# A change to a kernel

A Trainium2 kernel in raw Bass. Each change is traced through the code before it is run; then its result is given, and at the end why.

## The inputs

From the reference program:

~~~python
kernel_name = 'mk_vit_tower_cls_d1_tok_img256_r4_bac19c'
~~~

The reference program's inputs, by name, type and shape:

~~~text
x: float32 [8, 64, 128, 64]
cls_tok: float32 [1, 1, 64]
L0_tok_W: float32 [64, 1152]
L0_attn_WQ: float32 [64, 64]
L0_attn_WK: float32 [64, 64]
L0_attn_WV: float32 [64, 64]
L0_ffn_Wr: float32 [64, 8]
L0_ffn_br: float32 [8]
L0_ffn_W1: float32 [8, 64, 64]
L0_ffn_b1: float32 [8, 64]
L0_ffn_g1: float32 [8, 64]
L0_ffn_be1: float32 [8, 64]
L0_ffn_m1: float32 [8, 64]
L0_ffn_v1: float32 [8, 64]
L0_ffn_W2: float32 [8, 64, 64]
L0_ffn_b2: float32 [8, 64]
L0_ffn_g2: float32 [8, 64]
L0_ffn_be2: float32 [8, 64]
L0_ffn_m2: float32 [8, 64]
L0_ffn_v2: float32 [8, 64]
L0_ffn_Wo: float32 [8, 64, 64]
L0_ffn_bo: float32 [8, 64]
~~~

## The kernel

This version passes the check below. Parts that the changes do not touch are left out, as marked.

~~~python
from contextlib import ExitStack
import numpy as np
import concourse.bass as bass
from concourse import mybir
F32 = mybir.dt.float32
F32R = mybir.dt.float32r
ALU = mybir.AluOpType
ACT = mybir.ActivationFunctionType
AX = mybir.AxisListType.X
NB, C, T, V = 8, 64, 128, 64
D = 64
NTOK = 16
PATCH = 16
STEP = 8
S = V * NTOK
NT = S // 128
NF = PATCH // 2 + 1
NRI = 2 * NF
NANG = 34
PADF = (0, 1, 3, 5, 7)
NEXP, NPAIR = 8, 4
CH = 512
QG = 4
SCALE = 1.0 / np.sqrt(D)
EPS_SUM = 1e-9
EPS_LN = 1e-5
EPS_BN = 1e-3
def dft_table():
    circle = np.exp(-2j * np.pi * np.arange(PATCH) / PATCH) / np.sqrt(PATCH)
    circle = np.where(np.abs(circle.real) < 1e-9, 0.0, circle.real) + 1j * np.where(np.abs(circle.imag) < 1e-9, 0.0, circle.imag)
    turns = [circle[a % PATCH] for a in range(NANG)]
    pads = [sum(circle[(p * f) % PATCH] for p in range(STEP)) for f in PADF]
    co = np.array(turns + pads)
    out = np.zeros((128, NANG + len(PADF)))
    out[:64], out[64:] = co.real, co.imag
    return out.astype(np.float32)
def tower(nc, x, cls_tok, tok_W, WQ, WK, WV, Wr, br, W1, b1, g1, be1, m1, v1,
          W2, b2, g2, be2, m2, v2, Wo, bo, ident_in, dft_in, out):
    ctx = ExitStack()
    def sb(name, shape, dt=F32):
        return ctx.enter_context(nc.sbuf_tensor(name, shape, dt))
    def pb(name, shape, dt=F32):
        return ctx.enter_context(nc.psum_tensor(name, shape, dt))
    def sem(name):
        return ctx.enter_context(nc.semaphore(name))
    with ctx:
        XW = sb("XW", [128, NPAIR * (S + 128)])
        X1 = sb("X1", [128, 4096])
        X = [x_[:, 0:4096].rearrange("p (j r v) -> p j r v", j=16, r=4) for x_ in (XW, X1)]
        WB = XW[:, 0:4096].rearrange("p (e s) -> p e s", e=NEXP)
        Z = sb("Z", [128, S])
        Zv = Z[:, 0:CH].rearrange("p (v n) -> p v n", n=NTOK)
        H = sb("H", [128, NB, NT * D])
# ... lines 54 to 57 left out
        pick = sb("pick", [128, NPAIR, 2, D])
        bo2 = sb("bo2", [64, 2, D])
# ... lines 60 to 63 left out
        G = [sb(f"G{i}", [128, S]) for i in range(2)]
        EP = sb("EP", [128, 3, S])
        PT = [sb(f"PT{g}", [128, 4 * (g + 1), CH]) for g in range(2)]
        UT = sb("UT", [128, CH])
# ... lines 68 to 82 left out
        WVT = sb("WVT", [128, D])
# ... lines 84 to 93 left out
        Wof = sb("Wof", [128, NEXP, D])
        c2sel = sb("c2sel", [64, NEXP * 24])
# ... lines 96 to 133 left out
        wT = EPs[:, 0:CH]
# ... lines 135 to 140 left out
        Sp = [pb(f"Sp{i}", [128, 2 * CH]) for i in range(2)]
        PTp = [pb(f"PTp{i}", [128, CH]) for i in range(2)]
        MM = pb("MM", [128, 2 * CH])
        M0, M1 = MM[:, 0:CH], MM[:, CH:2 * CH]
        L1p = [[Sp[i][:, CH * c:CH * c + CH] for c in range(2)] for i in range(2)]
        L2p = [[PTp[0][:, :], PTp[1][:, :]], L1p[0]]
        yP = [[M0, M1], L1p[1]]
        Q0, Q1 = L1p[1]
# ... lines 149 to 174 left out
        l1_ready, h1_done, l2_ready, t_done = (
            sem(n) for n in "l1_ready h1_done l2_ready t_done".split())
# ... lines 177 to 180 left out
        once = {
            "pool_steps": """const_set const_set const_set const_set ag_z gwp_z bo_z wr_z u0_z pick_made pick_made c_var c_rstd bn_var bn_m bn_rstd bn_scale bn_ms bn_shift
                bn_c2z bn_diag bn_w2
                k_h1 k_h2 k_var k_rstd c_t""".split(),
            "act_steps": """c_sq a_copied a_copied a_copied a_copied bn_Tc c_e0Tc
                bn_row bn_neg bn_neg bn_c2 bn_c2 c_ag c_ag c_vecc c_vecc
                k_exp k_sq k_eTc q_cmc c_h1 c_h1 c_h1 c_h1 q_exp q_wTa q_wTc q_bcc q_bcc q_bcc q_bcc c_y""".split(),
            "dve_steps": """c_sum c_mean c_cent wef_done wef_done wef_done c_ss c_e0 c_w00p c_w00
                k_max k_max2 k_neg k_p0 k_tot k_rc k_a0 k_sum k_mean k_cent k_ss k_e2
                bn_bo q_lga c_m c_m q_lgb q_mx q_sub q_sum q_rc q_w q_w q_wc q_wTd q_wbc""".split(),
            "pe_steps": """a_ready bn_T c_e0T bn_rows c_vec k_r0T k_eT c_l1 q_lf c_l2 q_lg
                q_wT q_bc q_wb q_bc q_bc q_bc c_l3 c_tr""".split(),
        }
        pool_steps, act_steps, dve_steps, pe_steps = (sem(engine) for engine in once)
        def nth(step, n):
            engine, = (steps for steps in once.values() if step in steps)
            return [0, *(place + 1 for place, name in enumerate(engine) if name == step)][max(n, 0)]
        def up_to_last(batches):
            return min(batches, NB) if isinstance(batches, int) else batches
        def at(value):
            return max(value, 0) if isinstance(value, int) else value
        def bc(ap, n):
            return ap.unsqueeze(2).to_broadcast([ap.shape[0], ap.shape[1], n])
        def bct(ap, n):
            return ap.unsqueeze(1).to_broadcast([ap.shape[0], n, ap.shape[1]])
        def Hb(b, t0=0, n=NT):
            return H[:, bass.ds(b, 1), t0 * D:(t0 + n) * D].rearrange("p a (t d) -> p (a t) d", d=D)
        def chunks(t):
            if t < QG:
                return [(t, 0, t + 1)]
            return [(QG + 2 * (t - QG), 0, QG), (QG + 2 * (t - QG) + 1, QG, t - QG + 1)]
        NCH = 12
        def l2_bank(b, p):
            if (b, p) == (0, 1):
                return yP[0]
            return L2p[p % 2 if NPAIR * b + p >= NPAIR * (NB - 1) - 1 else 0]
        def place(t):
            return 2 * (t % QG) + t // QG
        block = ctx.enter_context(nc.Block())
        @block.sync
        def _(sp):
# ... lines 222 to 225 left out
            def load_first(b):
                src = x[b, :, :, :].rearrange("c (j h r) v -> c j h (r v)", h=2, r=4)
                for js, done in ((slice(0, 9), ld_xa[b]), (slice(9, 16), ld_x[b])):
                    for half in range(2):
                        sp.dma_start(X[b][64 * half:64 * half + 64, js, :, :].rearrange("p j r v -> p j (r v)"),
                                     src[:, js, half, :]).then_inc(done, 16)
            def load_x(b, q):
                sp.wait_ge(y_ready, at(b - 1))
                for half in range(2):
                    src = x[bass.ds(b, 1), :, :, :].rearrange("a c (j h r) v -> (a c) j h (r v)", h=2, r=4)
                    sp.dma_start(X[q][64 * half:64 * half + 64, :, :, :].rearrange("p j r v -> p j (r v)"),
                                 src[:, :, half, :]).then_inc(ld_x[q], 16)
# ... lines 238 to 245 left out
            for half in range(2):
                sp.dma_start(Wof[64 * half:64 * half + 64, :, :], Wo.rearrange("e h k -> h e k")).then_inc(ld_ffn, 16)
            sp.wait_ge(pool_steps, nth("wr_z", 1))
            for c in range(2):
                sp.dma_start(WrB[64 * c:64 * c + 64, NEXP * c:NEXP * c + NEXP], Wr).then_inc(ld_ffn, 16)
            for c in range(2):
                sp.dma_start(bo2[NEXP * c:NEXP * c + NEXP, c, :], bo).then_inc(ld_ffn, 16)
            sp.dma_start(brB[:, :], br.rearrange("(a e) -> a e", a=1).to_broadcast([128, NEXP])).then_inc(ld_ffn, 16)
            with sp.Fori(1, NB // 2) as j:
                load_x(2 * j, 0)
                load_x(2 * j + 1, 1)
            def store(k, b, c):
                sp.wait_ge(o_done, at(k + 1))
                dst = out[bass.ds(b, 1), 1 + CH * c:1 + CH * (c + 1), :].rearrange("a (t p) d -> p (a t) d", p=128)
                sp.dma_start(dst, O32[c][:, :, :]).then_inc(st_half[c], 16)
# ... lines 261 to 269 left out
        def _(pool):
# ... lines 271 to 276 left out
            pool.memset(gwp[:, :, :, :], 0.0).then_inc(pool_steps, 1)
            pool.memset(bo2[:, :, :], 0.0).then_inc(pool_steps, 1)
            pool.wait_ge(pool_steps, nth("bo_z", 1))
            pool.memset(WrB[:, :], 0.0).then_inc(pool_steps, 1)
# ... lines 281 to 291 left out
            pool.wait_ge(dve_steps, nth("c_ss", 1))
            pool.tensor_scalar(st[:, 2, 0:1], st[:, 1, 0:1], 1.0 / D, EPS_LN, ALU.mult, ALU.add).then_inc(pool_steps, 1)
            pool.wait_ge(pool_steps, nth("c_var", 1))
            pool.wait_ge(pool_steps, nth("const_set", 1))
            pool.tensor_tensor(st[:, 3, 0:1], st[:, 2, 0:1], half_m[:, 0:1], ALU.pow).then_inc(pool_steps, 1)
            pool.wait_ge(act_steps, nth("bn_Tc", 1))
            pool.tensor_scalar(bn[:, 1, :, :], bn[:, 1, :, :], 1.0, EPS_BN, ALU.mult, ALU.add).then_inc(pool_steps, 1)
            pool.tensor_tensor(bn[:, 2, :, :], bn[:, 2, :, :], bn[:, 3, :, :], ALU.subtract).then_inc(pool_steps, 1)
            pool.wait_ge(pool_steps, nth("bn_var", 1))
# ... lines 301 to 306 left out
            pool.wait_ge(pool_steps, nth("bn_ms", 1))
            pool.tensor_tensor(bn_c[:, :, :], bn[:, 2, :, :], bn[:, 4, :, :], ALU.add).then_inc(pool_steps, 1)
            pool.wait_ge(pool_steps, nth("bn_shift", 1))
            pool.memset(c2sel[:, :], 0.0).then_inc(pool_steps, 1)
            pool.wait_ge(pool_steps, nth("bn_c2z", 1))
            pool.tensor_tensor(dgs.rearrange("p (a n) -> p a n", a=NPAIR), bct(ident[:, :], NPAIR), bc(bn_s[:, 1, :], 128),
                               ALU.mult).then_inc(pool_steps, 1)
            def ln1_rstd(b):
                pool.wait_ge(n1_ss, at(b + 1))
                pool.sem_inc(passed_pool)
                pool.tensor_scalar(st[:, 2, :], st[:, 1, :], 1.0 / D, EPS_LN, ALU.mult, ALU.add).then_inc(n1_var, 1)
                pool.wait_ge(n1_var, at(b + 1))
                pool.sem_inc(passed_pool)
                pool.tensor_tensor(st[:, 3, :], st[:, 2, :], cst[:, 8:8 + NT], ALU.pow).then_inc(n1_rstd, 1)
            def tri(b, t):
                pool.wait_ge(exp_done, at(8 * b + t + 1))
                pool.sem_inc(passed_pool)
                blk_ = EP[:, t % 2, 128 * t:128 * t + 128]
                pool.affine_select(out=blk_, in_=blk_, compare_op=ALU.is_ge, fill=0.0, base=0,
                                   pattern=[[-1, 128]], channel_multiplier=1).then_inc(tri_done, 1)
# ... lines 327 to 339 left out
            def ln2_rstd(b):
                pool.wait_ge(n2_ss, at(b + 1))
                pool.sem_inc(passed_pool)
                pool.tensor_scalar(st2[:, 2, :], st2[:, 1, :], 1.0 / D, EPS_LN, ALU.mult, ALU.add).then_inc(n2_var, 1)
                pool.wait_ge(n2_var, at(b + 1))
                pool.sem_inc(passed_pool)
                pool.tensor_tensor(st2[:, 3, :], st2[:, 2, :], cst[:, 8:8 + NT], ALU.pow).then_inc(n2_rstd, 1)
            def feat_sum(b):
                pool.wait_ge(e2t_done, at(b + 1))
                pool.sem_inc(passed_pool)
                pool.wait_ge(facc_done, at(b + 1))
                pool.sem_inc(passed_pool)
                pool.tensor_tensor(facc[:, :, :], facc[:, :, :], E2T[:, bass.ds(b, 1), :], ALU.add).then_inc(facc_done, 1)
# ... lines 353 to 379 left out
            def class_h():
                pool.wait_ge(dve_steps, nth("k_a0", 1))
                pool.tensor_tensor(ccx[:, :], v0B[0:8, :], clsS[:, 6:7].to_broadcast([8, D]), ALU.mult).then_inc(pool_steps, 1)
                pool.wait_ge(pool_steps, nth("k_h1", 1))
                pool.tensor_tensor(h2c[:, :], ccx[:, :], c0B[0:8, :], ALU.add).then_inc(pool_steps, 1)
            def class_rstd():
                pool.wait_ge(dve_steps, nth("k_ss", 1))
                pool.tensor_scalar(clsS[:, 10:11], clsS[:, 9:10], 1.0 / D, EPS_LN, ALU.mult, ALU.add).then_inc(pool_steps, 1)
                pool.wait_ge(pool_steps, nth("k_var", 1))
                pool.tensor_tensor(clsS[:, 11:12], clsS[:, 10:11], cst[0:8, 8:9], ALU.pow).then_inc(pool_steps, 1)
# ... lines 390 to 397 left out
            def resid(b, c):
                hb = Hb(b, QG * c, QG)
                pool.tensor_tensor(hb, hb, wob[:, QG * c:QG * c + QG, :], ALU.add).then_inc(hw_done, 1)
# ... lines 401 to 409 left out
        def _(act):
            def copy(dst, src):
                return act.activation(dst, src, ACT.Copy)
# ... lines 413 to 428 left out
            def z_copy(b):
                act.wait_ge(y_ready, at(b + 1))
                act.wait_ge(zt_ready, at(b))
                copy(Zv, M0[:, :].rearrange("p (n v) -> p v n", n=NTOK)).then_inc(z_done, 1)
            def h_copy(b):
                act.wait_ge(zt_ready, at(b + 1))
                copy(Hb(b).rearrange("p (c i) d -> p c i d", c=2), M0[:, :].rearrange("p (i c d) -> p c i d", c=2, d=D))\
                    .then_inc(h_done, 1)
            def ln1_sq(b, q):
                act.wait_ge(n1_cent, at(b + 1))
                act.activation(sq[:, :, :], xc[:, :, :], ACT.Square).then_inc(n1_sq, 1)
            def et_copy(b, q):
                act.wait_ge(et_ready, at(b + 1))
                copy(eT[q][:, :], M1[:, :]).then_inc(et_done, 1)
            def sr_copy(b, q):
                act.wait_ge(sr_ready, at(b + 1))
                act.wait_ge(a0_done, at(2 * (b - 1)))
                copy(sr[q][:, :, :], PTp[1][:, 384:384 + 2 * NT].rearrange("p (t s) -> p t s", s=2)).then_inc(sr_done, 1)
            def g_copy(b, q):
                act.wait_ge(g_ready, at(b + 1))
                copy(G[q][:, CH:S], PTp[0][:, :]).then_inc(g1_done, 1)
                copy(G[q][:, 0:CH], M1[:, :]).then_inc(g0_done, 1)
            def expo(b, q, t):
                act.wait_ge(negm_done, at(8 * b + t + 1))
                act.wait_ge(p_done, at(8 * b + t - 1))
                n = 128 * (t + 1)
                act.activation(EP[:, t % 2, 0:n], Sp[t % 2][:, 0:n], ACT.Exp, bias=negm[q][:, t:t + 1],
                               scale=SCALE).then_inc(exp_done, 1)
            def pt_copy(b, t):
                for i, k0, n in chunks(t):
                    act.wait_ge(pt_ready, at(NCH * b + i + 1))
                    g, tq = t // QG, t % QG
                    if tq == 0:
                        act.wait_ge(u_ready, at(2 * (b - 1) + g + 1))
                    copy(PT[g][:, k0:k0 + n, 128 * tq:128 * tq + 128],
                         PTp[i % 2][:, 0:128 * n].rearrange("p (k q) -> p k q", q=128)).then_inc(pt_done, 1)
            def u_copy(b, g):
                act.wait_ge(u_ready, at(2 * b + g + 1))
                act.wait_ge(o_ready, at(2 * b + g - 1))
                if g == 0:
                    act.wait_ge(pool_steps, nth("u0_z", 1))
                    copy(U2[0][0:64, :], M1[0:64, :]).then_inc(u_done, 1)
                    copy(U2[0][64:128, 128:CH], M1[64:128, 128:CH]).then_inc(u_done, 1)
                else:
                    copy(U2[1][:, :], M1[:, :]).then_inc(u_done, 1)
            def class_exp(b, g):
                act.wait_ge(p0_arg, at(2 * b + g + 1))
                act.activation(pz[:, 1, :], pz[:, 0, :], ACT.Exp).then_inc(p0_exp, 1)
            def ln2_sq(b):
                act.wait_ge(n2_cent, at(b + 1))
                act.wait_ge(e2t_ready, at(b))
                act.activation(e232[:, :, :], xc2[:, :, :], ACT.Square).then_inc(n2_sq, 1)
            def e2t_copy(b):
                act.wait_ge(e2t_ready, at(b + 1))
                copy(E2T[:, bass.ds(b, 1), :], M1[:, :].unsqueeze(1)).then_inc(e2t_done, 1)
# ... lines 484 to 490 left out
            act.wait_ge(pe_steps, nth("bn_rows", 1))
            copy(s2B, Q0[:, 0:NPAIR * D]).then_inc(act_steps, 1)
            act.wait_ge(pool_steps, nth("bn_c2z", 1))
            for s, c2 in enumerate((Q0[:, 256:260], Q1[:, 256:260])):
                act.activation(negc2[:, s:NEXP:2], c2, ACT.Copy, scale=-1.0).then_inc(act_steps, 1)
            for s, c2 in enumerate((Q0[0:64, 256:260], Q1[0:64, 256:260])):
                copy(c2sel[:, 25 * s + 8::50], c2).then_inc(act_steps, 1)
            et_copy(0, 0)
            g_copy(0, 0)
            act.wait_ge(pe_steps, nth("c_vec", 1))
            act.wait_ge(pool_steps, nth("ag_z", 1))
            for c in range(2):
                copy(agT[64 * c:64 * c + 64, 2 * c:2 * c + 2], Q0[64 * c:64 * c + 64, 384:386]).then_inc(act_steps, 1)
            copy(ag[:, :, :], Q0[:, 0:2 * D].rearrange("p (a d) -> p a d", a=2)).then_inc(act_steps, 1)
            copy(v0B[:, :], Q0[:, 2 * D:3 * D]).then_inc(act_steps, 1)
            sr_copy(0, 0)
            z_copy(1)
            expo(0, 0, 0)
            h_copy(1)
            def body(b, q, first=False, last=False, y_next=True):
                for t in range(NT):
# ... lines 512 to 545 left out
                    if t == 3 and last:
                        act.wait_ge(dve_steps, nth("k_neg", 1))
                        act.activation(clsS[:, 3:4], clsS[:, 2:3], ACT.Exp).then_inc(act_steps, 1)
            def h1_pair(b, p):
                for c in range(2):
                    act.wait_ge(l1_ready, at(8 * b + 2 * p + c + 1))
                    act.wait_ge(l2_ready, at(8 * (b - 1) + 2 * p - 6))
                    act.activation(h1[b % 2][:, c, p, :], L1p[p % 2][c], ACT.Relu, bias=c1[:, p:p + 1],
                                   scale=s1[:, p:p + 1]).then_inc(h1_done, 1)
            body(0, 0, first=True)
            with act.Fori(0, NB // 2 - 2) as j:
# ... lines 557 to 561 left out
            b = NB - 1
            class_exp(b, 1)
            pt_copy(b, NT - 1)
            h1_pair(0, 0)
            h1_pair(0, 1)
            u_copy(b, 1)
            h1_pair(0, 2)
            h1_pair(0, 3)
            ln2_sq(b)
            act.wait_ge(dve_steps, nth("bn_bo", 1))
            copy(e2cT[:, :], M0[0:64, 128:136]).then_inc(act_steps, 1)
            copy(f64[:, :], M0[0:64, 144:272]).then_inc(act_steps, 1)
            h1_pair(1, 0)
            act.wait_ge(pe_steps, nth("c_l1", 1))
            for p in range(NPAIR):
                act.activation(h1c[:, p, :], M0[:, 352 + 8 * p:360 + 8 * p], ACT.Relu, bias=c1[:, p:p + 1],
                               scale=s1[:, p:p + 1]).then_inc(act_steps, 1)
            h1_pair(1, 1)
            e2t_copy(b)
            h1_pair(1, 2)
            act.wait_ge(dve_steps, nth("q_sub", 1))
            act.activation(gl9[:, :, :], gl9[:, :, :], ACT.Exp).then_inc(act_steps, 1)
            act.wait_ge(pe_steps, nth("q_wT", 1))
            copy(wT[:, 0:256], M0[:, 0:256]).then_inc(act_steps, 1)
            copy(wTc[:, :], M0[0:NEXP, 256:384]).then_inc(act_steps, 1)
            for i in range(NPAIR):
                act.wait_ge(pe_steps, nth("q_bc", i + 1))
                copy(WB[:, 2 * i:2 * i + 2, :], Sp[1 - i % 2][:, :].rearrange("p (e s) -> p e s", e=2)).then_inc(act_steps, 1)
            def y_copy(b, c):
                act.wait_ge(l3_ready, at(4 * b + 4))
                act.wait_ge(tr_ready, at(2 * b + c - 1))
                copy(yT[c][:, :], yP[b // (NB - 1)][c]).then_inc(y_done, 1)
            act.wait_ge(pe_steps, nth("c_l3", 1))
            copy(yTc[:, :], M1[0:64, 128:136]).then_inc(act_steps, 1)
            h1_pair(1, 3)
            h1_pair(2, 0)
            h1_pair(2, 1)
            for b in range(1, NB):
                y_copy(b - 1, 0)
                y_copy(b - 1, 1)
                for n in range(6 + 4 * b, min(10 + 4 * b, NPAIR * NB)):
                    h1_pair(n // NPAIR, n % NPAIR)
            y_copy(NB - 1, 0)
            y_copy(NB - 1, 1)
        @block.vector
        def _(dve):
            dve.wait_ge(ld_first, 32)
            dve.tensor_tensor(eye2[:, :], ident[:, 0:D], ident[:, D:2 * D], ALU.add).then_inc(eye2_done, 1)
            dve.wait_ge(eye2_done, 1)
            dve.tensor_tensor(turn[:, 0:22, :], bct(eye2[:, :], 22), bc(dft[:, 0:22], D), ALU.mult).then_inc(turn_low, 1)
# ... lines 612 to 617 left out
            dve.wait_ge(dve_steps, nth("c_mean", 1))
            dve.tensor_scalar(c1B[:, :], c0B[:, :], st[:, 0, 0:1], None, ALU.add).then_inc(dve_steps, 1)
            dve.wait_ge(wevn_ready, 1)
            dve.wait_ge(odd_done, 2)
            sumE = Sp[0][:, CH:CH + 5 * D].rearrange("p (r d) -> p r d", d=D)
            dve.tensor_tensor(Wef[:, 0:4, 0, :], sumE[:, 0:4, :], sumO[:, 0:4, :], ALU.add).then_inc(dve_steps, 1)
            dve.tensor_tensor(Wef[:, 0:4, 1, :], sumE[:, 0:4, :], sumO[:, 0:4, :], ALU.subtract).then_inc(dve_steps, 1)
            dve.tensor_tensor(Wef[64:128, 4, 1, :], sumE[64:128, 4, :], sumO[64:128, 4, :], ALU.subtract).then_inc(dve_steps, 1)
# ... lines 626 to 629 left out
            def ln1_centre(b):
                dve.wait_ge(h_done, at(b + 1))
                dve.sem_inc(passed_dve)
                dve.reduce_sum(st[:, 0, :], Hb(b), AX).then_inc(n1_sum, 1)
                dve.wait_ge(n1_sum, at(b + 1))
                dve.tensor_scalar(st[:, 0, :], st[:, 0, :], -1.0 / D, None, ALU.mult).then_inc(n1_mean, 1)
                dve.wait_ge(n1_mean, at(b + 1))
                dve.tensor_tensor(xc[:, :, :], Hb(b), bc(st[:, 0, :], D), ALU.add).then_inc(n1_cent, 1)
            def ln1_ss(b, q):
                dve.wait_ge(n1_sq, at(b + 1))
                dve.reduce_sum(st[:, 1, :], sq[:, :, :], AX).then_inc(n1_ss, 1)
            def ln1_e(b, q):
                dve.wait_ge(n1_rstd, at(b + 1))
                dve.wait_ge(u_ready, at(2 * (b - 1)))
                dve.tensor_tensor(e32[q][:, :, :].rearrange("p (i c) d -> p c i d", c=2),
                                  xc[:, :, :].rearrange("p (c i) d -> p c i d", c=2),
                                  st[:, 3, :].rearrange("p (c i) -> p c i", c=2).unsqueeze(3).to_broadcast([128, 2, QG, D]),
                                  ALU.mult).then_inc(e_done, 1)
            def ln1_sr(b, q):
                dve.wait_ge(sr_done, at(b + 1))
                dve.reduce_max(r0max[:, bass.ds(b, 1)], sr[q][:, :, 1], AX).then_inc(r0_done, 1)
            def smax(b, q, t):
                dve.wait_ge(s_ready, at(8 * b + t + 1))
                dve.reduce_max(rmax[:, t:t + 1], Sp[t % 2][:, :], AX).then_inc(max_done, 1)
                dve.wait_ge(max_done, at(8 * b + t + 1))
                dve.tensor_scalar(negm[q][:, t:t + 1], rmax[:, t:t + 1], sr[q][:, place(t), 0:1], -SCALE,
                                  ALU.max, ALU.mult).then_inc(negm_done, 1)
            def mask(b, q, t):
                dve.wait_ge(tri_done, at(8 * b + t + 1))
                dve.wait_ge(pt_ready, at(NCH * b + (chunks(t)[0][0])))
                n = 128 * (t + 1)
                dve.scalar_tensor_tensor(out=EP[:, 2, 0:n], in0=Sp[t % 2][:, 0:n], scalar=0.0, in1=EP[:, t % 2, 0:n],
                                         op0=ALU.not_equal, op1=ALU.mult,
                                         accum_out=rsum[q][:, t:t + 1]).then_inc(p_done, 1)
            def class_arg(b, q, g):
                ts = slice(QG * g, QG * g + QG)
                dve.wait_ge(pv_done, at(2 * b + g))
                dve.scalar_tensor_tensor(out=pz[:, 0, :], in0=sr[q][:, g:NT:2, 0], scalar=SCALE, in1=negm[q][:, ts],
                                         op0=ALU.mult, op1=ALU.add).then_inc(p0_arg, 1)
            def p0_rest(b, q, g):
                ts = slice(QG * g, QG * g + QG)
# ... lines 671 to 675 left out
                dve.scalar_tensor_tensor(out=pz[:, 3, :], in0=rsum[q][:, ts], scalar=EPS_SUM, in1=pz[:, 2, :],
                                         op0=ALU.add, op1=ALU.add).then_inc(tot_done, 1)
                dve.wait_ge(tot_done, at(2 * b + g + 1))
                dve.reciprocal(pz[:, 3, :], pz[:, 3, :]).then_inc(rinv_done, 1)
                dve.wait_ge(rinv_done, at(2 * b + g + 1))
                dve.tensor_tensor(pz[:, 4, :], pz[:, 2, :], pz[:, 3, :], ALU.mult).then_inc(a0_done, 1)
            def o_norm(b, g):
                dve.wait_ge(o_ready, at(2 * b + g + 1))
                dve.wait_ge(h2_done, at(2 * b + g))
                dve.tensor_tensor(ot[:, :, :], M1[:, 0:QG * D].rearrange("p (t d) -> p t d", d=D), bc(pz[:, 3, :], D),
                                  ALU.mult).then_inc(ot_done, 1)
            def ln2_centre(b):
                dve.wait_ge(h2_done, at(2 * b + 2))
                dve.sem_inc(passed_dve)
                dve.reduce_sum(st2[:, 0, :], Hb(b), AX).then_inc(n2_sum, 1)
                dve.wait_ge(n2_sum, at(b + 1))
                dve.tensor_scalar(st2[:, 0, :], st2[:, 0, :], -1.0 / D, None, ALU.mult).then_inc(n2_mean, 1)
                dve.wait_ge(n2_mean, at(b + 1))
                dve.tensor_tensor(xc2[:, :, :], Hb(b), bc(st2[:, 0, :], D), ALU.add).then_inc(n2_cent, 1)
            def ln2_ss(b):
                dve.wait_ge(n2_sq, at(b + 1))
                dve.reduce_sum(st2[:, 1, :], e232[:, :, :], AX).then_inc(n2_ss, 1)
            def ln2_e(b):
                dve.wait_ge(n2_rstd, at(b + 1))
                dve.tensor_tensor(e2tok, xc2[:, :, :].rearrange("p (c i) d -> p c i d", c=2),
                                  st2[:, 3, :].rearrange("p (c i) -> p c i", c=2).unsqueeze(3).to_broadcast([128, 2, QG, D]),
                                  ALU.mult).then_inc(e2_done, 1)
# ... lines 703 to 707 left out
            def class_max():
                dve.wait_ge(pe_steps, nth("k_r0T", 1))
                dve.reduce_max(clsS[:, 0:1], M0[0:8, 0:128], AX).then_inc(dve_steps, 1)
                dve.wait_ge(dve_steps, nth("k_max", 1))
                dve.tensor_scalar(clsS[:, 1:2], clsS[:, 0:1], w00[0:8, 0:1], -SCALE, ALU.max, ALU.mult).then_inc(dve_steps, 1)
                dve.wait_ge(dve_steps, nth("k_max2", 1))
                dve.scalar_tensor_tensor(out=clsS[:, 2:3], in0=w00[0:8, 0:1], scalar=SCALE, in1=clsS[:, 1:2],
                                         op0=ALU.mult, op1=ALU.add).then_inc(dve_steps, 1)
            def class_weight():
                dve.wait_ge(act_steps, nth("k_exp", 1))
                dve.scalar_tensor_tensor(out=clsS[:, 4:5], in0=w00[0:8, 0:1], scalar=0.0, in1=clsS[:, 3:4],
                                         op0=ALU.not_equal, op1=ALU.mult).then_inc(dve_steps, 1)
                dve.wait_ge(dve_steps, nth("k_p0", 1))
                dve.tensor_scalar(clsS[:, 5:6], clsS[:, 4:5], EPS_SUM, None, ALU.add).then_inc(dve_steps, 1)
                dve.wait_ge(dve_steps, nth("k_tot", 1))
                dve.reciprocal(clsS[:, 5:6], clsS[:, 5:6]).then_inc(dve_steps, 1)
                dve.wait_ge(dve_steps, nth("k_rc", 1))
                dve.tensor_tensor(clsS[:, 6:7], clsS[:, 4:5], clsS[:, 5:6], ALU.mult).then_inc(dve_steps, 1)
            def class_centre():
                dve.wait_ge(pool_steps, nth("k_h2", 1))
                dve.reduce_sum(clsS[:, 7:8], h2c[:, :], AX).then_inc(dve_steps, 1)
                dve.wait_ge(dve_steps, nth("k_sum", 1))
                dve.tensor_scalar(clsS[:, 8:9], clsS[:, 7:8], -1.0 / D, None, ALU.mult).then_inc(dve_steps, 1)
                dve.wait_ge(dve_steps, nth("k_mean", 1))
                dve.tensor_scalar(ccx[:, :], h2c[:, :], clsS[:, 8:9], None, ALU.add).then_inc(dve_steps, 1)
            def class_ss():
                dve.wait_ge(act_steps, nth("k_sq", 1))
                dve.reduce_sum(clsS[:, 9:10], e2c[:, :], AX).then_inc(dve_steps, 1)
# ... lines 736 to 787 left out
                body(2 * j + 2, 0)
            body(NB - 1, 1, last=True)
            b = NB - 1
            class_arg(b, 1, 1)
            p0_rest(b, 1, 1)
            dve.wait_ge(pool_steps, nth("k_rstd", 1))
            dve.tensor_scalar(e2c[:, :], ccx[:, :], clsS[:, 11:12], None, ALU.mult).then_inc(dve_steps, 1)
            o_norm(b, 1)
            ln2_centre(b)
            dve.wait_ge(pe_steps, nth("k_eT", 1))
            dve.tensor_tensor(bo2[0:2 * NEXP, :, :], M0[0:2 * NEXP, 384:CH].rearrange("p (c d) -> p c d", c=2), bo2[0:2 * NEXP, :, :],
                              ALU.add).then_inc(dve_steps, 1)
            ln2_ss(b)
            ln2_e(b)
            dve.wait_ge(pe_steps, nth("q_lf", 1))
            dve.scalar_tensor_tensor(out=gl9[:, :, :], in0=M0[:, 0:72].rearrange("p (t e) -> p t e", e=NEXP), scalar=1.0 / NB,
                                     in1=bct(brB[:, :], 9), op0=ALU.mult, op1=ALU.add).then_inc(dve_steps, 1)
            dve.wait_ge(pe_steps, nth("c_l2", 1))
            for s in range(2):
                dve.tensor_tensor(t2c[:, s:NEXP:2, :], (PTp[s][0:64, 0:32]).rearrange("p (a n) -> p a n", n=8),
                                  bc(negc2[0:64, s:NEXP:2], 8), ALU.max).then_inc(dve_steps, 1)
            dve.wait_ge(pe_steps, nth("q_lg", 1))
            dve.wait_ge(dve_steps, nth("q_lga", 1))
            dve.scalar_tensor_tensor(out=gl9[:, 0:NT, :], in0=M0[:, 0:64].rearrange("p (t e) -> p t e", e=NEXP),
                                     scalar=1.0 / NB, in1=gl9[:, 0:NT, :], op0=ALU.mult, op1=ALU.add).then_inc(dve_steps, 1)
            dve.wait_ge(dve_steps, nth("q_lgb", 1))
            dve.reduce_max(gs9[:, 0, :], gl9[:, :, :], AX).then_inc(dve_steps, 1)
            dve.wait_ge(dve_steps, nth("q_mx", 1))
            dve.tensor_tensor(gl9[:, :, :], gl9[:, :, :], bc(gs9[:, 0, :], NEXP), ALU.subtract).then_inc(dve_steps, 1)
            dve.wait_ge(act_steps, nth("q_exp", 1))
            dve.reduce_sum(gs9[:, 1, :], gl9[:, :, :], AX).then_inc(dve_steps, 1)
            dve.wait_ge(dve_steps, nth("q_sum", 1))
            dve.reciprocal(gs9[:, 2, :], gs9[:, 1, :]).then_inc(dve_steps, 1)
            dve.wait_ge(dve_steps, nth("q_rc", 1))
            for r in range(2):
                dve.tensor_tensor(gwp[:, :, r, 0:2 * NEXP].rearrange("p i (c e) -> p i c e", c=2),
                                  gl9[:, 0:NT, :].rearrange("p (i c) e -> p i c e", c=2),
                                  gs9[:, 2, 0:NT].rearrange("p (i c) -> p i c", c=2).unsqueeze(3).to_broadcast([128, QG, 2, NEXP]),
                                  ALU.mult).then_inc(dve_steps, 1)
            dve.tensor_tensor(gw9[:, NT:NT + 1, :], gl9[:, NT:NT + 1, :], bc(gs9[:, 2, NT:NT + 1], NEXP), ALU.mult).then_inc(dve_steps, 1)
            dve.wait_ge(pe_steps, nth("q_wT", 1))
            dve.tensor_copy(wT[:, 256:CH], M1[:, 0:256]).then_inc(dve_steps, 1)
            def gated(b, p):
                for s in range(2):
                    e = 2 * p + s
                    dve.wait_ge(l2_ready, at(8 * b + e + 1))
                    dve.wait_ge(l3_ready, at(4 * (b - 1) + p - 3))
                    dve.scalar_tensor_tensor(out=t2[b % 2][e], in0=l2_bank(b, p)[s], scalar=negc2[:, e:e + 1], in1=WB[:, e, :],
                                             op0=ALU.max, op1=ALU.mult).then_inc(t_done, 1)
            def out_add(b, c):
                dve.wait_ge(tr_ready, at(2 * b + c + 1))
                dve.wait_ge(hw_done, at(2 * b + c + 2))
                dve.wait_ge(st_half[c], at(16 * b))
                y = yP[b // (NB - 1)][c].rearrange("p (t s d) -> p t s d", s=2, d=D)
                dve.tensor_tensor(O32[c][:, :, :], y[:, :, 0, :], Hb(b, QG * c, QG), ALU.add).then_inc(oa_done, 1)
                dve.wait_ge(oa_done, at(2 * b + c + 1))
                dve.tensor_tensor(O32[c][:, :, :], y[:, :, 1, :], O32[c][:, :, :], ALU.add).then_inc(o_done, 1)
            dve.wait_ge(pe_steps, nth("q_wb", 1))
            dve.tensor_copy(wob[:, 0:NT, :].rearrange("p (c i) d -> p i c d", c=2), M0[:, :].rearrange("p (i c d) -> p i c d", c=2, d=D))
            dve.tensor_copy(wob[:, NT, :], M1[:, 0:D]).then_inc(dve_steps, 1)
            for p in range(NPAIR):
                dve.wait_ge(act_steps, nth("q_bcc", p + 1))
                gated(0, p)
            dve.wait_ge(pe_steps, nth("c_tr", 1))
            dve.wait_ge(hw_done, 1)
            dve.tensor_tensor(Oc[:, :], M1[0:8, 192:192 + D], h2c[:, :], ALU.add).then_inc(oc_done, 1)
            for b in range(1, NB):
                gated(b, 0)
# ... lines 856 to 866 left out
        def _(pe):
            ON = dict(start=True, stop=True)
            def fold(c0, freqs):
                for f in freqs:
                    if f == 7:
                        pe.wait_ge(turn_high, 1)
                    for half in range(2):
                        a = (4 * half * f) % PATCH
                        ang = turn[:, a:a + 3 * f + 1:f, :] if f else bct(turn[:, 0, :], 4)
                        pe.matmul(Sp[0][64 * half:64 * half + 64, c0:c0 + 4 * D], Wraw[:, f, :], ang,
                                  start=(f == freqs[0]), stop=(f == freqs[-1]), skip_group_check=True)
            def fold_pad(c0, freqs):
                for f in freqs:
                    ins = pe.matmul(Sp[0][64:128, c0 + 4 * D:c0 + 5 * D], Wraw[:, f, :], turn[:, NANG + PADF.index(f), :],
                                    start=(f == freqs[0]), stop=(f == freqs[-1]), skip_group_check=True)
                return ins
# ... lines 883 to 907 left out
            def y_pad(q):
                for c in range(2):
                    ins = pe.matmul(M0[64 * c:64 * c + 64, CH - 32:CH], Wef[64:128, 4, 1, :], X[q][64:128, 15, 3, 32 * c:32 * c + 32],
                                    start=False, stop=True, skip_group_check=True)
                return ins
# ... lines 913 to 926 left out
            def z_turn(b):
                pe.wait_ge(z_done, at(b + 1))
                for i in range(QG):
                    ins = pe.transpose(M0[:, 128 * i:128 * i + 128], Z[:, 128 * i:128 * i + 128], ident[:, :])
                ins.then_inc(zt_ready, 1)
            def e_turn(b, q):
                pe.wait_ge(e_done, at(b + 1))
                pe.wait_ge(ot_done, at(2 * (b - 1)))
                for i in range(QG):
                    ins = pe.transpose(M1[:, 128 * i:128 * i + 128], e32[q][:, 2 * i:2 * i + 2, :], ident[:, :])
                ins.then_inc(et_ready, 1)
            def g_pair(b, q):
                pe.wait_ge(et_done, at(b + 1))
                pe.wait_ge(pt_done, at(NCH * (b - 1) + 3))
                for c in range(2):
                    rows = slice(64 * c, 64 * c + 64)
                    ins = pe.matmul((M1, PTp[0])[c][:, :], A32[rows, :, :], eT[q][rows, :], **ON)
                ins.then_inc(g_ready, 1)
            def sr_turn(b, q):
                pe.wait_ge(pt_done, at(NCH * (b - 1) + 4))
                for i in range(QG):
                    ins = pe.matmul(PTp[1][:, 384 + 4 * i:388 + 4 * i], eT[q][:, 128 * i:128 * i + 128], agT[:, :], **ON)
                ins.then_inc(sr_ready, 1)
# ... lines 950 to 976 left out
            def u_group(b, q, g):
                pe.wait_ge(pt_done, at(NCH * b + (NCH if g else QG)))
                pe.wait_ge(ot_done, at(2 * b + g))
                if g == 0:
# ... lines 981 to 991 left out
            def o_group(b, g):
                pe.wait_ge(u_done, at(3 * b + g + 2))
                for i in range(QG):
                    ins = pe.matmul(M1[:, D * i:D * i + D], U2[g][:, 128 * i:128 * i + 128], WVT[:, :], **ON)
                ins.then_inc(o_ready, 1)
            def e2_turn(b):
                pe.wait_ge(e2_done, at(b + 1))
                for i in range(QG):
                    ins = pe.transpose(M1[:, 128 * i:128 * i + 128], e232[:, 2 * i:2 * i + 2, :], ident[:, :])
                ins.then_inc(e2t_ready, 1)
# ... lines 1002 to 1034 left out
            g_pair(0, 0)
            pe.wait_ge(act_steps, nth("bn_c2", 2))
            for c in range(2):
                pe.matmul(Q0[64 * c:64 * c + 64, 384:385], AT32[:, :], e0T[:, 0:1], **ON)
            pe.matmul(Q0[:, 385:386], A32[0:64, :, :], e0T[:, 0:1], **ON)
            pe.matmul(Q0[:, 0:D], e0T[:, :], AT32[:, :], **ON)
            pe.matmul(Q0[:, D:2 * D], e0T[:, :], A32[0:64, 0, :], **ON)
            pe.matmul(Q0[:, 2 * D:3 * D], e0T[:, :], WVT[0:64, :], **ON).then_inc(pe_steps, 1)
            score(0, 0, 0)
            pe.wait_ge(act_steps, nth("c_ag", 2))
# ... lines 1045 to 1089 left out
            body(NB - 1, 1, last=True, y_next=False)
            b = NB - 1
            pe.wait_ge(ld_ffn, 16 * 11)
            pe.wait_ge(pool_steps, nth("bn_w2", 1))
            def layer1(b, p):
                pe.wait_ge(e2t_done, at(b + 1))
                if b == 0 and p < 2:
                    pe.wait_ge(p_done, at(8 * NB - 1 + p))
                if (b, p) in ((1, 3), (2, 0)):
                    pe.wait_ge(act_steps, nth("q_bcc", 6 - p if b == 1 else 4))
                pe.wait_ge(h1_done, at(8 * b + 2 * p - 2))
                for s in range(2):
                    for c in range(2):
                        rows = slice(64 * c, 64 * c + 64)
                        ins = pe.matmul(L1p[p % 2][c][64 * s:64 * s + 64, :], W1f[rows, 128 * p + 64 * s:128 * p + 64 * s + 64],
                                        E2T[rows, b, :], **ON)
                        if s == 1:
                            ins.then_inc(l1_ready, 1)
            def layer2(b, p):
                if b == 0 and p == 0:
                    pe.wait_ge(dve_steps, nth("c_m", 2))
                elif b == 0 and p == 1:
                    pe.wait_ge(dve_steps, nth("q_wbc", 1))
                elif b == 0 and p == 2:
                    pe.wait_ge(t_done, 2)
                else:
                    pe.wait_ge(t_done, at(8 * b + 2 * p - (2 if NPAIR * b + p >= NPAIR * (NB - 1) - 1 else 0)))
                if (b, p) == (NB - 2, 3):
                    pe.wait_ge(h1_done, 8 * (NB - 1) + 6)
                pe.wait_ge(h1_done, at(8 * b + 2 * p + 2))
                for c in range(2):
                    for s in range(2):
                        rows = slice(64 * s, 64 * s + 64)
                        ins = pe.matmul(l2_bank(b, p)[s][64 * c:64 * c + 64, :], W2f[rows, p, :], h1[b % 2][rows, c, p, :], **ON)
                        if c == 1:
                            ins.then_inc(l2_ready, 1)
            def layer3(b, j):
                if j == 0 and b == 0:
                    pe.wait_ge(oc_done, 1)
                    pe.wait_ge(dve_steps, nth("q_wbc", 1))
                elif j == 0 and b < NB - 1:
                    pe.wait_ge(o_done, at(2 * b))
                elif j == 0:
                    pe.wait_ge(h1_done, 8 * NB)
                pe.wait_ge(t_done, at(8 * b + 2 * j + 2))
                for s in range(2):
                    for c in range(2):
                        rows = slice(64 * c, 64 * c + 64)
                        ins = pe.matmul(yP[b // (NB - 1)][c][64 * s:64 * s + 64, :], Wof[rows, 2 * j + s, :], t2[b % 2][2 * j + s][rows, :],
                                        start=(j == 0), stop=(j == NPAIR - 1), skip_group_check=True)
                ins.then_inc(l3_ready, 1)
            def turn_out(b, c):
                pe.wait_ge(y_done, at(2 * b + c + 1))
                for i in range(QG):
                    ins = pe.transpose(yP[b // (NB - 1)][c][:, 128 * i:128 * i + 128], yT[c][:, 128 * i:128 * i + 128], ident[:, :])
                ins.then_inc(tr_ready, 1)
            def weight_rows(i):
                if i < 2:
                    pe.wait_ge(h1_done, 12 + 2 * i)
                else:
                    pe.wait_ge(act_steps, nth("q_bcc", i - 1))
                for r in range(2):
                    rows = slice(64 * r, 64 * r + 64)
                    ins = pe.matmul(L1p[1 - i % 2][r], pick[rows, i, :, :], wT[rows, :], **ON)
                ins.then_inc(pe_steps, 1)
            layer1(0, 0)
            layer1(0, 1)
            u_group(b, 1, 1)
            layer1(0, 2)
            o_group(b, 1)
            layer1(0, 3)
            pe.wait_ge(dve_steps, nth("k_max", 1))
            pe.wait_ge(dve_steps, nth("k_e2", 1))
            pe.wait_ge(act_steps, nth("bn_c2", 2))
            for c in range(2):
                for e in range(NEXP):
                    k = 24 * e + 8 - 8 * c
                    pe.matmul(M0[0:2 * NEXP, 384 + D * c:384 + D * c + D], c2sel[:, k:k + 16], Wof[0:64, e, :],
                              start=(e == 0), stop=(e == NEXP - 1))
            pe.transpose(M0[0:64, 128:136], e2c[:, :], ident[0:8, 0:8])
            pe.matmul(M0[0:64, 144:272], e2c[:, :], onesf[0:8, 0:128], **ON).then_inc(pe_steps, 1)
            layer1(1, 0)
            pe.wait_ge(facc_done, NB)
            pe.wait_ge(act_steps, nth("q_cmc", 1))
            pe.wait_ge(dve_steps, nth("bn_bo", 1))
            for p in range(NPAIR):
                ins = pe.matmul(M0[:, 352 + 8 * p:360 + 8 * p], W1f[0:64, 128 * p:128 * p + 128], e2cT[:, :], **ON)
            ins.then_inc(pe_steps, 1)
            layer1(1, 1)
            pe.wait_ge(act_steps, nth("c_h1", NPAIR))
            for i in range(QG):
                pe.matmul(M0[:, 16 * i:16 * i + 16], facc[:, 0, 128 * i:128 * i + 128], WrB[:, :], **ON)
            pe.matmul(M0[:, 64:72], f64[:, :], WrB[0:64, 0:NEXP], **ON).then_inc(pe_steps, 1)
            pe.wait_ge(pt_done, at(NCH * NB))
            for p in range(NPAIR):
# ... lines 1185 to 1188 left out
            pe.wait_ge(ot_done, at(2 * NB))
            e2_turn(b)
            layer1(1, 2)
            pe.wait_ge(e2t_done, at(NB))
            pe.wait_ge(dve_steps, nth("q_lga", 1))
            for i in range(QG):
                ins = pe.matmul(M0[:, 16 * i:16 * i + 16], E2T[:, b, 128 * i:128 * i + 128], WrB[:, :], **ON)
            ins.then_inc(pe_steps, 1)
            layer2(0, 0)
            pe.wait_ge(dve_steps, nth("q_w", 2))
            for i in range(QG):
                pe.transpose((M0, M1)[i // 2][:, 128 * (i % 2):128 * (i % 2) + 128], gwp[:, i, :, :], ident[:, :])
            pe.wait_ge(dve_steps, nth("q_wc", 1))
            pe.transpose(M0[0:NEXP, 256:384], gw9[:, NT, :], ident[:, :]).then_inc(pe_steps, 1)
            pe.wait_ge(act_steps, nth("q_wTa", 1))
            pe.wait_ge(dve_steps, nth("q_wTd", 1))
            weight_rows(0)
            pe.wait_ge(act_steps, nth("q_wTc", 1))
            for i in range(QG):
                pe.matmul(M0[:, 128 * i:128 * i + 128], wT[0:64, 128 * i:128 * i + 128], bo2[:, :, :], **ON)
            pe.matmul(M1[:, 0:D], wTc[:, :], bo2[0:NEXP, 0, :], **ON).then_inc(pe_steps, 1)
            weight_rows(1)
            layer2(0, 1)
            weight_rows(2)
            layer2(0, 2)
            weight_rows(3)
            pe.wait_ge(t_done, 4)
            pe.wait_ge(pool_steps, nth("c_t", 1))
            for e in range(NEXP):
                ins = pe.matmul(M1[0:64, 128:136], Wof[0:64, e, :], t2c[:, e, :], start=(e == 0), stop=(e == NEXP - 1),
                                skip_group_check=True)
            ins.then_inc(pe_steps, 1)
            layer1(1, 3)
            layer2(0, 3)
            layer1(2, 0)
            pe.wait_ge(act_steps, nth("c_y", 1))
            pe.transpose(M1[0:8, 192:192 + D], yTc[:, :], ident[0:64, 0:64]).then_inc(pe_steps, 1)
            layer1(2, 1)
            layer3(0, 0)
            layer3(0, 1)
            def layer1_pairs(first, count):
                for n in range(first, min(first + count, NPAIR * NB)):
                    layer1(n // NPAIR, n % NPAIR)
            for b in range(1, NB):
# ... lines 1233 to 1248 left out
_INS = ['x', 'cls_tok', 'L0_tok_W', 'L0_attn_WQ', 'L0_attn_WK', 'L0_attn_WV', 'L0_ffn_Wr', 'L0_ffn_br', 'L0_ffn_W1',
        'L0_ffn_b1', 'L0_ffn_g1', 'L0_ffn_be1', 'L0_ffn_m1', 'L0_ffn_v1', 'L0_ffn_W2', 'L0_ffn_b2', 'L0_ffn_g2',
        'L0_ffn_be2', 'L0_ffn_m2', 'L0_ffn_v2', 'L0_ffn_Wo', 'L0_ffn_bo']
_OUTS = [((NB, S + 1, D), 'float32')]
def kernel(**inputs):
# ... lines 1254 to 1263 left out
    for name, a in arrays.items():
        args.append(nc.dram_tensor(name, a.shape, _mybir.dt.from_np(a.dtype), kind="ExternalInput").ap())
    for i, (shape, dtype) in enumerate(_OUTS):
        dt = _mybir.dt.from_np(_np.dtype(dtype))
        args.append(nc.dram_tensor(f"out_{i}_dram", shape, dt, kind="ExternalOutput").ap())
# ... lines 1269 to 1273 left out
~~~

## The check

Each version is built for the chip and then run in the instruction-level simulator with its race detector on. The run must end, and the outputs must be finite and agree with the reference within bounds. A version can fail by a data race, a semaphore race, a deadlock, NaN or inf, wrong values, a read of memory that it has not written, or a refusal by the build. The simulator fills memory that was never written with NaN and refuses most reads of bytes that still belong to an earlier tile. The race detector takes semaphore waits and drains, with what follows from them, as order. Queue order serves between TensorE's matmuls and transposes, except in the row-tile case below; on another engine it does not order a compute instruction's write after an earlier compute instruction's read, whatever the distance. It also counts as data races, when nothing orders them, two engines on one PSUM bank and 32-partition quadrant, reads included; two matmuls from different row tiles of one tiling mode into one bank and quadrant; and two Pool instructions in which different Q7 cores both read or both write the same 16 partitions, the cores being counted from each operand's start partition. A wait on an engine's compute instruction covers its earlier compute instructions. Most reads of SBUF or PSUM bytes last written under another tensor's name are refused, padding included.

## Change 1, to the kernel above

~~~diff
--- before.py
+++ after.py
@@ -187,9 +187,9 @@
                 k_exp k_sq k_eTc q_cmc c_h1 c_h1 c_h1 c_h1 q_exp q_wTa q_wTc q_bcc q_bcc q_bcc q_bcc c_y""".split(),
             "dve_steps": """c_sum c_mean c_cent wef_done wef_done wef_done c_ss c_e0 c_w00p c_w00
                 k_max k_max2 k_neg k_p0 k_tot k_rc k_a0 k_sum k_mean k_cent k_ss k_e2
-                bn_bo q_lga c_m c_m q_lgb q_mx q_sub q_sum q_rc q_w q_w q_wc q_wTd q_wbc""".split(),
+                q_lga c_m c_m q_lgb q_mx q_sub q_sum q_rc q_w q_w q_wc q_wTd bn_bo q_wbc""".split(),
             "pe_steps": """a_ready bn_T c_e0T bn_rows c_vec k_r0T k_eT c_l1 q_lf c_l2 q_lg
-                q_wT q_bc q_wb q_bc q_bc q_bc c_l3 c_tr""".split(),
+                q_bo q_wT q_bc q_wb q_bc q_bc q_bc c_l3 c_tr""".split(),
         }
         pool_steps, act_steps, dve_steps, pe_steps = (sem(engine) for engine in once)
         def nth(step, n):
@@ -568,7 +568,7 @@
             h1_pair(0, 2)
             h1_pair(0, 3)
             ln2_sq(b)
-            act.wait_ge(dve_steps, nth("bn_bo", 1))
+            act.wait_ge(pe_steps, nth("k_eT", 1))
             copy(e2cT[:, :], M0[0:64, 128:136]).then_inc(act_steps, 1)
             copy(f64[:, :], M0[0:64, 144:272]).then_inc(act_steps, 1)
             h1_pair(1, 0)
@@ -586,15 +586,15 @@
             copy(wTc[:, :], M0[0:NEXP, 256:384]).then_inc(act_steps, 1)
             for i in range(NPAIR):
                 act.wait_ge(pe_steps, nth("q_bc", i + 1))
-                copy(WB[:, 2 * i:2 * i + 2, :], Sp[1 - i % 2][:, :].rearrange("p (e s) -> p e s", e=2)).then_inc(act_steps, 1)
+                copy(WB[:, 2 * i:2 * i + 2, :], Sp[i % 2][:, :].rearrange("p (e s) -> p e s", e=2)).then_inc(act_steps, 1)
             def y_copy(b, c):
                 act.wait_ge(l3_ready, at(4 * b + 4))
                 act.wait_ge(tr_ready, at(2 * b + c - 1))
                 copy(yT[c][:, :], yP[b // (NB - 1)][c]).then_inc(y_done, 1)
             act.wait_ge(pe_steps, nth("c_l3", 1))
             copy(yTc[:, :], M1[0:64, 128:136]).then_inc(act_steps, 1)
+            h1_pair(2, 0)
             h1_pair(1, 3)
-            h1_pair(2, 0)
             h1_pair(2, 1)
             for b in range(1, NB):
                 y_copy(b - 1, 0)
@@ -794,9 +794,6 @@
             dve.tensor_scalar(e2c[:, :], ccx[:, :], clsS[:, 11:12], None, ALU.mult).then_inc(dve_steps, 1)
             o_norm(b, 1)
             ln2_centre(b)
-            dve.wait_ge(pe_steps, nth("k_eT", 1))
-            dve.tensor_tensor(bo2[0:2 * NEXP, :, :], M0[0:2 * NEXP, 384:CH].rearrange("p (c d) -> p c d", c=2), bo2[0:2 * NEXP, :, :],
-                              ALU.add).then_inc(dve_steps, 1)
             ln2_ss(b)
             ln2_e(b)
             dve.wait_ge(pe_steps, nth("q_lf", 1))
@@ -827,6 +824,9 @@
             dve.tensor_tensor(gw9[:, NT:NT + 1, :], gl9[:, NT:NT + 1, :], bc(gs9[:, 2, NT:NT + 1], NEXP), ALU.mult).then_inc(dve_steps, 1)
             dve.wait_ge(pe_steps, nth("q_wT", 1))
             dve.tensor_copy(wT[:, 256:CH], M1[:, 0:256]).then_inc(dve_steps, 1)
+            dve.wait_ge(pe_steps, nth("q_bo", 1))
+            dve.tensor_tensor(bo2[0:2 * NEXP, :, :], Q0[0:2 * NEXP, 0:128].rearrange("p (c d) -> p c d", c=2), bo2[0:2 * NEXP, :, :],
+                              ALU.add).then_inc(dve_steps, 1)
             def gated(b, p):
                 for s in range(2):
                     e = 2 * p + s
@@ -1096,7 +1096,7 @@
                 if b == 0 and p < 2:
                     pe.wait_ge(p_done, at(8 * NB - 1 + p))
                 if (b, p) in ((1, 3), (2, 0)):
-                    pe.wait_ge(act_steps, nth("q_bcc", 6 - p if b == 1 else 4))
+                    pe.wait_ge(act_steps, nth("q_bcc", 4 if b == 1 else 3))
                 pe.wait_ge(h1_done, at(8 * b + 2 * p - 2))
                 for s in range(2):
                     for c in range(2):
@@ -1144,13 +1144,15 @@
                     ins = pe.transpose(yP[b // (NB - 1)][c][:, 128 * i:128 * i + 128], yT[c][:, 128 * i:128 * i + 128], ident[:, :])
                 ins.then_inc(tr_ready, 1)
             def weight_rows(i):
-                if i < 2:
-                    pe.wait_ge(h1_done, 12 + 2 * i)
+                if i == 0:
+                    pe.wait_ge(h1_done, 14)
+                elif i == 1:
+                    pe.wait_ge(dve_steps, nth("bn_bo", 1))
                 else:
                     pe.wait_ge(act_steps, nth("q_bcc", i - 1))
                 for r in range(2):
                     rows = slice(64 * r, 64 * r + 64)
-                    ins = pe.matmul(L1p[1 - i % 2][r], pick[rows, i, :, :], wT[rows, :], **ON)
+                    ins = pe.matmul(L1p[i % 2][r], pick[rows, i, :, :], wT[rows, :], **ON)
                 ins.then_inc(pe_steps, 1)
             layer1(0, 0)
             layer1(0, 1)
@@ -1160,18 +1162,11 @@
             layer1(0, 3)
             pe.wait_ge(dve_steps, nth("k_max", 1))
             pe.wait_ge(dve_steps, nth("k_e2", 1))
-            pe.wait_ge(act_steps, nth("bn_c2", 2))
-            for c in range(2):
-                for e in range(NEXP):
-                    k = 24 * e + 8 - 8 * c
-                    pe.matmul(M0[0:2 * NEXP, 384 + D * c:384 + D * c + D], c2sel[:, k:k + 16], Wof[0:64, e, :],
-                              start=(e == 0), stop=(e == NEXP - 1))
             pe.transpose(M0[0:64, 128:136], e2c[:, :], ident[0:8, 0:8])
             pe.matmul(M0[0:64, 144:272], e2c[:, :], onesf[0:8, 0:128], **ON).then_inc(pe_steps, 1)
             layer1(1, 0)
             pe.wait_ge(facc_done, NB)
             pe.wait_ge(act_steps, nth("q_cmc", 1))
-            pe.wait_ge(dve_steps, nth("bn_bo", 1))
             for p in range(NPAIR):
                 ins = pe.matmul(M0[:, 352 + 8 * p:360 + 8 * p], W1f[0:64, 128 * p:128 * p + 128], e2cT[:, :], **ON)
             ins.then_inc(pe_steps, 1)
@@ -1195,6 +1190,13 @@
                 ins = pe.matmul(M0[:, 16 * i:16 * i + 16], E2T[:, b, 128 * i:128 * i + 128], WrB[:, :], **ON)
             ins.then_inc(pe_steps, 1)
             layer2(0, 0)
+            pe.wait_ge(h1_done, 12)
+            for c in range(2):
+                for e in range(NEXP):
+                    k = 24 * e + 8 - 8 * c
+                    ins = pe.matmul(Q0[0:2 * NEXP, D * c:D * c + D], c2sel[:, k:k + 16], Wof[0:64, e, :],
+                                    start=(e == 0), stop=(e == NEXP - 1))
+            ins.then_inc(pe_steps, 1)
             pe.wait_ge(dve_steps, nth("q_w", 2))
             for i in range(QG):
                 pe.transpose((M0, M1)[i // 2][:, 128 * (i % 2):128 * (i % 2) + 128], gwp[:, i, :, :], ident[:, :])
@@ -1204,6 +1206,7 @@
             pe.wait_ge(dve_steps, nth("q_wTd", 1))
             weight_rows(0)
             pe.wait_ge(act_steps, nth("q_wTc", 1))
+            pe.wait_ge(dve_steps, nth("bn_bo", 1))
             for i in range(QG):
                 pe.matmul(M0[:, 128 * i:128 * i + 128], wT[0:64, 128 * i:128 * i + 128], bo2[:, :, :], **ON)
             pe.matmul(M1[:, 0:D], wTc[:, :], bo2[0:NEXP, 0, :], **ON).then_inc(pe_steps, 1)
@@ -1218,9 +1221,9 @@
                 ins = pe.matmul(M1[0:64, 128:136], Wof[0:64, e, :], t2c[:, e, :], start=(e == 0), stop=(e == NEXP - 1),
                                 skip_group_check=True)
             ins.then_inc(pe_steps, 1)
+            layer1(2, 0)
+            layer2(0, 3)
             layer1(1, 3)
-            layer2(0, 3)
-            layer1(2, 0)
             pe.wait_ge(act_steps, nth("c_y", 1))
             pe.transpose(M1[0:8, 192:192 + D], yTc[:, :], ident[0:64, 0:64]).then_inc(pe_steps, 1)
             layer1(2, 1)
~~~

### Trace

1. Hunks in order:
 - `dve_steps`: `bn_bo` moves to between `q_wTd` and `q_wbc`. `pe_steps`: `q_bo` is added before `q_wT`.
 - ACT: the `e2cT`/`f64` copies wait on `k_eT` instead of `bn_bo`.
 - ACT: the WB copies read `Sp[i % 2]` instead of `Sp[1 - i % 2]`.
 - ACT: `h1_pair(2, 0)` now comes before `h1_pair(1, 3)`.
 - DVE: the `bo2` add leaves its old place and returns after `wT`, reading `Q0` instead of M0.
 - PE `layer1`: waits `q_bcc` 4 for (1,3) and 3 for (2,0).
 - PE `weight_rows`: new waits, target `L1p[i % 2]`.
 - PE: the c2sel × Wof matmuls leave M0 and write Q0 after `layer2(0, 0)`, with `h1_done` 12 before them. The `bn_c2` wait and one `bn_bo` wait go.
 - PE: a `bn_bo` wait is added before the `bo2` matmuls.
 - PE: order becomes `layer1(2, 0)`, `layer2(0, 3)`, `layer1(1, 3)`.

2. Do the step lists match the code? DVE issues two `q_w`, then `q_wc`, the `wT` copy (`q_wTd`), the `bo2` add (`bn_bo`), then the `wob` copies (`q_wbc`). PE issues `q_lg`, `layer2(0, 0)` (which uses `l2_ready`), `q_bo`, `q_wT`. Both agree with the lists, and the counts are otherwise unchanged.

3. ACT copies of M0. `k_eT` now sits on the ones matmul, and the transpose before it on PE is covered. ACT reads M0 columns 128:272 after that. PE next writes M0 in `c_l1`, behind `pe.wait_ge(act_steps, nth("q_cmc", 1))`, which is the f64 copy's increment. The DVE reader of M0 that needed the removed `bn_bo` wait is gone too, so nothing remains for that wait to protect there.

4. Q0 reuse. `Q0` is `L1p[1][0]`, the first bank of Sp[1]. ACT's pair order up to there is (0,0) to (0,3), (1,0), (1,1), (1,2), giving `h1_done` 2, 4, 6, 8, 10, 12, 14. The last Sp[1] reader before `q_bo` is (1,1), ending at 12, and `pe.wait_ge(h1_done, 12)` covers it. Two groups share the bank, but the c = 0 group ends before c = 1 starts, and they use disjoint columns, so the cleared written-bits harm nothing. Both operands are SBUF fp32 on 64 partitions, and the DVE add takes one PSUM input. `c2sel` was already waited for by PE through `bn_c2` 2 after `g_pair(0, 0)`, so dropping the second wait loses no order.

5. `bo2`. DVE writes it after `q_bo`. PE passed `ld_ffn` 16 * 11 long before `q_bo`, so the loads and the Pool zeroing are covered through it. PE reads `bo2` only after the added `bn_bo` wait. Can this be a cycle? DVE needs `q_wT` and `q_bo`, both issued earlier on PE; PE needs `q_wTd`, then `bn_bo`. No cycle appears.

6. `weight_rows` with i = 0..3 writes Sp[0], Sp[1], Sp[0], Sp[1].
 - i = 0: `h1_done` 14 covers (1,2), the last reader of Sp[0].
 - i = 1: `bn_bo` covers DVE's read of Q0; Sp[1]'s second bank was last read by (1,1), covered by 12.
 - i = 2: `q_bcc` 1 is the copy of Sp[0].
 - i = 3: `q_bcc` 2 is the copy of Sp[1].
 ACT reads `Sp[i % 2]`, so source and target agree.

7. `layer1(2, 0)` writes `L1p[0]` = Sp[0] after `q_bcc` 3 (i = 2, Sp[0]). `layer1(1, 3)` writes `L1p[1]` = Sp[1] after `q_bcc` 4 (i = 3, Sp[1]). Their WB readers are finished.

8. Does the swap starve ACT? `l1_ready` is 14 after seven pairs. `layer1(2, 0)` takes it to 16, `layer1(1, 3)` to 18. ACT's `h1_pair(2, 0)` waits for `8 * 2 + 0 + c + 1` = 17 and 18, so it starts only when `layer1(1, 3)` has delivered. PE reaches that: `layer2(0, 3)` wants `t_done` 6, met by `gated(0, 2)` after `q_bcc` 3, and `h1_done` 8. `layer1(1, 3)` wants `q_bcc` 4 and `h1_done` 12. Then `h1_pair(1, 3)` wants 15 and 16, already reached. There is no deadlock, only a late start, and both reads see finished matmuls.

9. What does `h1_done` mean now? ACT's increments are: (2,0) gives 15 and 16, (1,3) gives 17 and 18, (2,1) gives 19 and 20. The next Sp[1] writer is `layer1(2, 1)`, whose wait is `pe.wait_ge(h1_done, at(8 * b + 2 * p - 2))` = 16 + 2 - 2 = 16. Before the change 16 meant that (1,3) was done. Now 16 is met by `h1_pair(2, 0)`, while `h1_pair(1, 3)` has still to read `L1p[1][0]` and `L1p[1][1]`.

10. Does something else between hold PE back? After `layer1(1, 3)` come `pe.wait_ge(act_steps, nth("c_y", 1))`, the `yTc` transpose and `layer1(2, 1)`. The `c_y` copy precedes `h1_pair(2, 0)` on ACT, so it orders nothing after it. `e2t_done` is old. The `q_bcc` test holds only for (1,3) and (2,0). So after `h1_done` reaches 16, PE writes Sp[1] with the W1 product of (2,1), while ACT starts its read of the same banks for (1,3). The writes cover partitions 0-127 of both banks, as the ACT reads do. The suspicion stands. PE and ACT would be in one PSUM bank and quadrant unordered; the PSUM page of the Trainium skill says that the hardware does not arbitrate this and raises a collision.

11. Remaining places: `layer1(2, 2)` waits for 18, while the Sp[0] reader (2,0) ended at 16, so it is closed. `layer2(1, 3)` waits for 16 at least by its own `h1_done` term, but it comes later in the PE program; its neighbours are partly left out. This does not alter the finding.

12. Weighing: the builder sees nothing illegal, and no wait is unreachable. The first fault is the write of Sp[1] by `layer1(2, 1)` against `h1_pair(1, 3)`'s read, with only `h1_done` 16 between, a count that the swap now gives to (2,0). It is unordered on every schedule, and wrong values could only follow from it. The forecast is a data race.

Verdict before the run: it fails with a data race (chance of passing: 3 in 100).

### Result

The version failed with a data race.

~~~text
PsumBankConflict: PSUM bank conflict (core 0): PE WRITE(Sp1) and the earlier Activation READ(Sp1) both use PSUM bank 2, partitions 0-31, and nothing orders them: the earlier instruction is Activation instruction #338 and engine PE is only synchronized with Activation instructions through #337.
Prior Instruction I-1350 : ACT Activation wait:S[l2_ready]>=0 out=[dt.float32@X1_set+1536:[[4096, 128], [1, 512]]] in=[dt.float32@Sp1_set:[[1024, 128], [1, 512]], dt.float32@bn_c_set+3:[[8, 128], [1, 1]], dt.float32@bn_s_set+3:[[8, 128], [1, 1]], 0] func=ActivationFunctionType.Relu  update:S[h1_done]++1
Current Instruction I-4067 :  PE Matmult wait:S[h1_done]>=16 out=[dt.float32@Sp1_set:[[1024, 64], [1, 512]]] in=[dt.float32@E2T_set+1024:[[4096, 64], [1, 512]], dt.float32@W1f_set+128:[[512, 64], [1, 64]]] start_tensor_calc=True stop_tensor_calc=True tile_size=(64, 64) tile_position=(0, 0) 
~~~

## Trying a fix

Steps 9 and 10 found this: the Matmult's `h1_done` >= 16 is `layer1(2, 1)`; Activation #338 is the first read of `h1_pair(1, 3)`, past #337. The repair tried here waits for 18. Restoring only ACT's order would let `l1_ready` 15 and 16 stand for `layer1(2, 0)`.

~~~diff
--- before.py
+++ after.py
@@ -1098,5 +1098,5 @@
                 if (b, p) in ((1, 3), (2, 0)):
                     pe.wait_ge(act_steps, nth("q_bcc", 4 if b == 1 else 3))
-                pe.wait_ge(h1_done, at(8 * b + 2 * p - 2))
+                pe.wait_ge(h1_done, at(8 * b + 2 * p - (0 if (b, p) == (2, 1) else 2)))
                 for s in range(2):
                     for c in range(2):
~~~

For (2, 1) the wait becomes 18, the second increment of `h1_pair(1, 3)`. That pair needs only `layer1(2, 0)` and `layer1(1, 3)`, both issued earlier on PE, so no cycle arises. The later `layer2(1, 3)` also names 16, but PE has then already passed 18, so its operand is finished. The remaining risk is a second race in the left-out loop, which the first stop hid; the printed counts show none. Chance of passing: 88 in 100.

The patched version passed the check.

The run confirms that 18 orders `layer1(2, 1)` behind both reads of `h1_pair(1, 3)`; the patched version was not run on a chip. This cures the fault and keeps the whole change. "needs only" is false: ACT comes first through `c_y` and `h1_pair(2, 0)`, with `l2_ready` 2. That `layer2(1, 3)` follows rests partly on left-out loop lines. No hunk was tested alone.

## Why change 1 failed

A count says how many reads ACT has finished, not which pair they belong to. In `layer1`, the term `8 * b + 2 * p - 2` names the pair two places earlier in numeric order, which is the previous user of the same banks, and the count stood for that pair because ACT drained the pairs in numeric order. For (2,1) the previous user of Sp[1] is (1,3), which the swap puts two increments later.

A chip is exposed too. The Trainium skill's PSUM page says that a TensorE write beside a ScalarE access in one bank and quadrant is not arbitrated but raises a collision, with wrong data for the reader. The write could also replace sums not yet read. Not run.

The trace in hindsight. The forecast was right. Steps 9 and 10 decided it, and step 8's recount holds: `l1_ready` 17 and 18 come from `layer1(1, 3)`, so there is no deadlock. Step 11 leaves `layer2(1, 3)` partly on left-out lines: its own `h1_done` wait, 8 + 6 + 2 = 16, likewise no longer covers the ACT write of `h1[1]` for p = 3. In the patched version the 18 that PE has already passed covers that write, provided that `layer2(1, 3)` follows `layer1(2, 1)`, as the printed order suggests. The patched version passes with the hunks of steps 3 to 7 as they stand, which bears those steps out together, not one by one.

To carry over. When a change swaps the order in which one engine drains buffers under a shared counter, recompute for every wait on that counter which drain now supplies the awaited value, including waits the diff leaves untouched.
